# A change to a kernel

A Trainium2 kernel in raw Bass. Each change is traced through the code before it is run; then its result is given, and at the end why.

## The inputs

From the reference program:

~~~python
kernel_name = 'mk_decoder_postln_d2_seqx_r8_19b94d'
~~~

The reference program's inputs, by name, type and shape:

~~~text
x: float32 [16, 128, 128]
ctx_1024: float32 [16, 128, 128]
pos_S2: int32 [128]
mask_BxS2_ik0: int32 [16, 128]
L0_attn_Wq: float32 [128, 128]
L0_attn_bq: float32 [128]
L0_attn_Wl: float32 [128, 32]
L0_attn_bl: float32 [32]
L0_attn_Wk: float32 [32, 128]
L0_attn_bk: float32 [128]
L0_attn_Wv: float32 [32, 128]
L0_attn_bv: float32 [128]
L0_attn_Wo: float32 [128, 128]
L0_attn_bo: float32 [128]
L0_xattn_wq: float32 [128, 128]
L0_xattn_wk: float32 [128, 128]
L0_xattn_wv: float32 [128, 128]
L0_xattn_wo_w: float32 [128, 128]
L0_xattn_wo_b: float32 [128]
L0_ffn_attention_mask: float32 [4, 1, 512, 512]
L0_ffn_position_ids: int32 [4, 512]
L0_ffn_router_w: float32 [128, 1]
L0_ffn_router_b: float32 [1]
L0_ffn_wq: float32 [128, 128]
L0_ffn_wk: float32 [128, 128]
L0_ffn_wv: float32 [128, 128]
L0_ffn_wo: float32 [128, 128]
L0_ffn_w1: float32 [128, 512]
L0_ffn_w2: float32 [512, 128]
L0_ffn_ln1: float32 [128]
L0_ffn_ln2: float32 [128]
L1_attn_adaptive_scale: float32 [16]
L1_attn_Wq: float32 [1024, 128]
L1_attn_bq: float32 [1024]
L1_attn_Wk: float32 [1024, 128]
L1_attn_bk: float32 [1024]
L1_attn_Wv: float32 [1024, 128]
L1_attn_bv: float32 [1024]
L1_attn_Wo: float32 [128, 1024]
L1_attn_bo: float32 [128]
L1_attn_gamma: float32 [128]
L1_attn_beta: float32 [128]
L1_xattn_Wq: float32 [128, 128]
L1_xattn_bq: float32 [128]
L1_xattn_Wk: float32 [128, 128]
L1_xattn_bk: float32 [128]
L1_xattn_Wv: float32 [128, 128]
L1_xattn_bv: float32 [128]
L1_xattn_Wp: float32 [128, 128]
L1_xattn_bp: float32 [128]
L1_ffn_wf: float32 [128, 128]
L1_ffn_uf: float32 [128, 128]
L1_ffn_bf: float32 [128]
L1_ffn_wi: float32 [128, 128]
L1_ffn_ui: float32 [128, 128]
L1_ffn_bi: float32 [128]
L1_ffn_wc: float32 [128, 128]
L1_ffn_uc: float32 [128, 128]
L1_ffn_bc: float32 [128]
L1_ffn_wo: float32 [128, 128]
L1_ffn_uo: float32 [128, 128]
L1_ffn_bo: float32 [128]
L1_ffn_in_c: float32 [128]
~~~

## The kernel

This version passes the check below. Parts that the changes do not touch are left out, as marked.

~~~python
from contextlib import ExitStack
import concourse.bass as bass
import numpy as np
from concourse import mybir
ALU = mybir.AluOpType
ACT = mybir.ActivationFunctionType
AX = mybir.AxisListType
F32 = mybir.dt.float32
BF16 = mybir.dt.bfloat16
I32 = mybir.dt.int32
B, S, D = 16, 128, 128
H = 16
# ... lines 13 to 71 left out
PACKS = {"first": FIRST, "second": SECOND, "late": LATE, "last": LAST, "constants": CONSTANTS}
# ... lines 73 to 75 left out
def width(entries):
    return sum(entry[-1] for entry in entries)
def setup_small_heads(nc, ps, sb, packs, X, dram):
    S_ps, PT_ps, O_ps, M_ps = ps
    with ExitStack() as ctx:
# ... lines 81 to 90 left out
        def _(sp):
# ... lines 92 to 94 left out
            sp.dma_start(packs["second"][:], dram["second"]).then_inc(loaded, 16)
# ... lines 96 to 108 left out
        def _(pe):
# ... lines 110 to 116 left out
            nc.tensor.matmul(O_ps[:, 0:D], sb["spread"][:, 0:D], sb["a_o"][:], start=True, stop=True)\
                .then_inc(products_a, 1)
        @block.vector
        def _(dve):
# ... lines 121 to 192 left out
            nc.vector.tensor_scalar(sb["spread"][:, 0:D], sb["ones"][:], sb["a_vb"][:], None, ALU.mult)\
# ... lines 194 to 205 left out
def small_head_attention(nc, block, ctx, name, banks, sb, X, stages, own_outputs=None, later_loads=None, late_loaded=None,
                         layer=None):
    N = B * len(stages)
    steps, routes = own_outputs is not None, late_loaded is not None
# ... lines 210 to 222 left out
    def front(b):
        before = sum(B if "rope" in w else B // 2 for w in stages[:b // B])
        return before + (b % B if roped(b) else b % B // 2)
    def plain_fronts(b):
        return sum(B // 2 for w in stages[:b // B] if "rope" not in w) + (0 if roped(b) else b % B // 2)
    def rope_fronts(b):
        return sum(B for w in stages[:b // B] if "rope" in w) + (b % B if roped(b) else 0)
# ... lines 230 to 239 left out
    def turned(t):
        return banks[:, 0, 0:S] if routes and t >= N else xr_ps
    def gathered(t):
        return banks[:, 1, 0:TOP] if routes and t >= N else O_ps[:, 0:TOP]
# ... lines 244 to 264 left out
    if steps or routes:
# ... lines 266 to 269 left out
    if routes:
        rank_products, weight_ready, compared, rank_step, chosen_done, chosen_ready, scaled = (
            sem(n) for n in ("rank_products", "weight_ready", "compared", "rank_step", "chosen_done",
                             "chosen_ready", "scaled"))
    slots_of = range(-8, N + (8 if routes else 7))
    def has(b):
        return 0 <= b < N
    def routed(b):
        return routes and N - B <= b < N
    def ranked(t):
        return sum(min(max(t - 6 - (N - B) + 1 - k, 0), B) for k in range(3))
    @block.sync
    def _(sp):
# ... lines 283 to 288 left out
        def slot(t):
# ... lines 290 to 306 left out
        for t in slots_of:
            slot(t)
    @block.tensor
    def _(pe):
# ... lines 311 to 344 left out
        def values(b):
# ... lines 346 to 418 left out
            pe.wait_ge(rank_step, 2 * z + 2)
            nc.tensor.matmul(gathered(t), X[:, z, :], sb["sel"][:, z, :], start=True, stop=True).then_inc(chosen_done, 1)
        def slot(t):
            i, o, n, y, zx, zg = t - 1, t - 2, t - 3, t - 4, t - 5, t - 6
            even = t % 2 == 0
            if t == N - B:
                after(pe, late_loaded, 16 * LATE_LOADS if routes else 0)
            for g in range(2):
                if has(t) and g:
                    causal_mask(t, g, S_ps, "causal", max_ready)
                if has(i) and g:
                    causal_mask(i, g, T_ps, "causal_t", exp_ready)
                if has(t):
                    scores(t, g)
                if has(i):
# ... lines 434 to 439 stand in the diff
                    pe.wait_ge(ont_ready, y + 1)
                    after(pe, y_ready, y)
                if routed(t - 7):
                    pe.wait_ge(weight_ready, t - 7 - (N - B) + 1)
                if routed(t - 8):
                    pe.wait_ge(compared, 2 * (t - 8 - (N - B)) + 4)
                if routed(t - 9):
                    pe.wait_ge(rank_step, 2 * (t - 9 - (N - B)) + 1)
                if has(n):
                    pe.wait_ge(o_ready, n + 1)
                    for u in range(2):
                        last = nc.tensor.transpose(OT_ps[:, u * S:(u + 1) * S], sb["O"][:, u * S:(u + 1) * S],
                                                   sb["ident"][:])
                    last.then_inc(ot_done, 1)
                if routes:
                    ranking(t)
                if has(y):
                    nc.tensor.matmul(Y_ps, sb["ONT"][:], stage(y)["o"][:], start=True, stop=True).then_inc(out_done, 1)
                if has(t + 2) and even:
                    pe.wait_ge(xt_ready, min(t + 6, N - 2) // 2 + 1)
                    if steps:
                        after(pe, gates_ready, zg)
                    values_projected(t + 2)
                if has(t + 6) and roped(t + 6):
                    queries_and_keys(t + 6)
                if has(t + 5) and not roped(t + 5) and not even:
# ... lines 466 to 474 stand in the diff
                layer.tensor(pe, 0, "keys", 0, 1)
            if routes and t == N + 3:
                layer.tensor(pe, 0, "keys", 2, 3)
            if routes and t == N + 4:
                layer.tensor(pe, 0, "values", 0, 1)
            if routes and t == N + 5:
                layer.tensor(pe, 0, "values", 2, 3)
                layer.tensor(pe, 0, "biases")
            if routes and t == N + 6:
                layer.tensor(pe, 0, "attended")
            if routes and t == N + 7:
                layer.tensor(pe, 0, "projected")
            if routed(t - 9):
                pe.wait_ge(chosen_ready, t - 9 - (N - B) + 1)
            if has(o):
# ... lines 490 to 493 left out
                values(o)
# ... lines 495 to 519 left out
        for t in slots_of:
            slot(t)
        if routes:
            pe.wait_ge(chosen_ready, B)
    @block.scalar
    def _(act):
# ... lines 526 to 554 left out
        def chosen_out(z):
            act.wait_ge(chosen_done, z + 1)
            nc.scalar.activation(sb["xsT"][:, z * TOP:(z + 1) * TOP], gathered(z + 8 + N - B), ACT.Copy).then_inc(chosen_ready, 1)
# ... lines 558 to 562 left out
            if at == 1:
                act.wait_ge(scaled, 1)
                nc.scalar.activation(sb["c_qkv"][:], sb["c_qkv"][:], ACT.Identity, scale=sb["c_ln1"][:])
            if at == 2:
                nc.scalar.activation(sb["c_w1"][:], sb["c_w1"][:], ACT.Identity, scale=sb["c_ln2"][:])
            if at == 3:
                nc.scalar.activation(sb["c_w2"][:], sb["c_w2"][:], ACT.Copy, scale=0.5)
            if at == 4:
                nc.scalar.activation(sb["r_u"][:], sb["r_u"][:], ACT.Copy, scale=0.5)
            if at == 5:
                nc.scalar.activation(sb["r_uo"][:], sb["r_uo"][:], ACT.Copy, scale=0.5)
                nc.scalar.activation(sb["r_bf"][:], sb["r_bf0"][:], ACT.Copy, scale=0.5)
                nc.scalar.activation(sb["r_bi"][:], sb["r_bi0"][:], ACT.Copy, scale=0.5)
                nc.scalar.activation(sb["r_c0"][:], sb["r_c00"][:], ACT.Copy, scale=2.0)
        def slot(t):
            i, o, n, zx, zg = t - 1, t - 2, t - 3, t - 5, t - 6
# ... lines 579 to 584 stand in the diff
                act.wait_ge(v_done, (t + 2) // 2 + 1)
                nc.scalar.activation(
                    Vx[:, (t + 2) // 2 % 3, :, :].rearrange("p k (g s c) -> p (k g) s c", s=4, c=SLOT)[:, :, 0:4:3, 0:HD],
                    V_ps.rearrange("p (g s c) -> p g s c", s=2, c=HD), ACT.Copy).then_inc(v_ready, 1)
            if has(t + 4) and even and not roped(t + 4):
                high_parts(t + 4)
            if has(i):
                exps(i, 1)
            if has(o):
                act.wait_ge(pv_done, o + 1)
                after(act, ot_done, o)
                nc.scalar.activation(sb["O"][:], O_ps, ACT.Copy).then_inc(o_ready, 1)
# ... lines 597 to 604 stand in the diff
                act.wait_ge(ont_done, n + 1)
                after(act, out_done, n)
                if steps and has(zx):
                    act.wait_ge(xr_done, zx + 1)
                if routed(t - 8) and t < N:
                    act.wait_ge(chosen_done, t - 8 - (N - B) + 1)
                if routed(zx) and t < N:
                    act.wait_ge(xr_done, zx - (N - B) + 1)
                nc.scalar.activation(sb["ONT"][:], ONT_ps, ACT.Copy).then_inc(ont_ready, 1)
            if steps and has(zg):
                gates_out(zg)
            if steps and has(zx):
                act.wait_ge(xr_done, zx + 1)
                nc.scalar.activation(sb["xr"][:], xr_ps, ACT.Copy).then_inc(xr_ready, 1)
            if routed(zx):
                act.wait_ge(xr_done, zx - (N - B) + 1)
# ... lines 621 to 633 left out
            if routes:
                later_weights(t - (N - B + 4))
            if routes and t == N + 1:
                layer.scalar(act, 0, "spread biases")
            if routes and t == N + 3:
                layer.scalar(act, 0, "exps")
            if routes and t == N + 5:
                layer.scalar(act, 0, "biases")
        for t in slots_of:
            slot(t)
    @block.vector
    def _(dve):
# ... lines 646 to 662 left out
        def slot(t):
# ... lines 664 to 679 left out
            if routes and ranked(t) > ranked(t - 1):
# ... lines 681 to 703 left out
            if routes and t == N:
                layer.vector(dve, 0, "gather")
            if routes and t == N + 1:
                layer.vector(dve, 0, "rotate")
            if routes and t == N + 2:
                layer.vector(dve, 0, "keys", 0, 1)
            if routes and t == N + 3:
                layer.vector(dve, 0, "keys", 2, 3)
                layer.vector(dve, 0, "shifted")
            if routes and t == N + 4:
                layer.vector(dve, 0, "sums")
                layer.vector(dve, 0, "values", 0, 1)
            if routes and t == N + 5:
                layer.vector(dve, 0, "values", 2, 3)
                layer.vector(dve, 0, "attended")
            if routes and t == N + 7:
                layer.vector(dve, 0, "first sum")
# ... lines 721 to 746 left out
        if routes:
# ... lines 748 to 751 left out
        for t in slots_of:
            slot(t)
# ... lines 754 to 756 left out
    def _(pool):
        def normalise(b):
# ... lines 759 to 765 left out
            nc.gpsimd.tensor_tensor(sb["rstd"][:], sb["ve"][:], sb["mhalf"][:], ALU.pow).then_inc(rstd_ready, 1)
            pool.wait_ge(rstd_ready, b + 1)
            pool.wait_ge(nmean_ready, b + 1)
            nc.gpsimd.tensor_scalar(X[:, b % B, :], Ys[b % 2][:], sb["nmean"][:], sb["rstd"][:], ALU.add, ALU.mult)\
                .then_inc(x_new, 1)
        def slot(t):
            n, v = t - 3, t - 5
            if has(v):
                normalise(v)
# ... lines 775 to 810 left out
            if routes and t == N:
                layer.pool(pool, 0, "rstd")
            if routes and t == N + 5:
                layer.pool(pool, 0, "early sum")
            if routes and t == N + 6:
                layer.pool(pool, 0, "biases")
            if routes and t == N + 7:
                layer.pool(pool, 0, "rstd2")
                layer.pool(pool, 0, "scaled")
        for t in slots_of:
            slot(t)
# ... lines 822 to 830 left out
class RoutedLayer:
    def __init__(self, nc, ctx, ps_all, sb, X):
        self.nc, self.sb, self.X, self.ps_all = nc, sb, X, ps_all
        self.ev, self.nth = [], None
        for tile in range(NT):
            ev, self.nth = counted(
                nc, ctx, f"tile{tile}",
                tensor="gathered_act gathered_dve dense_mask k0 k1 k2 k3 v0 v1 v2 v3 attended_t projected x1n_t "
                       "hidden ff scattered0 scattered1",
                scalar="u_ready tokens_sb selT_ready exps attended_sb x1n_sb hidden_sb0 hidden_sb1 tanhs0 tanhs1 "
                       "normed_act",
                pool="rstd v_early rstd2 scaled_x rstd_ln0 rstd_ln1",
                vector="cs_prod cs_ready wsel slot_w factor squares square_sum mean_square "
                       "mask_prod mask_ready qkv_ready rot_sin rot_cos roped k0_prod k0_sum k1_prod k1_sum k2_prod "
                       "k2_sum k3_prod k3_sum masked row_max shifted row_sum row_inv v0_prod v1_prod v2_prod v3_prod "
                       "v_late v_fours v_twos v_sum attended x1 squares2 square_sum2 mean_square2 x1n cubed0 cubed1 "
                       "inner0 inner1 gated0 gated1 x2 spread_x2 y0 stats0 var0 y1 shift stats1 var1 normed_dve")
            self.ev.append(ev)
        self.once, self.nth_once = counted(nc, ctx, "once", tensor="biases", scalar="biases_spread biases_sb",
# ... lines 850 to 854 left out
        self.spread = big[:, 1920:2944].rearrange("p (b d) -> p b d", b=NB)
# ... lines 856 to 867 left out
    def tensor(self, pe, tile, step, *parts):
        nc, sb, ev, nth, rows = self.nc, self.sb, self.ev[tile], self.nth, self.rows(tile)
        a, b = self.banks(tile, step not in ("gather", "mask", "keys", "values"))
        sel = sb["sel"][:, self.batches(tile), :].rearrange("p b r -> p (b r)")
        if step == "gather":
# ... lines 873 to 886 left out
        if step in ("keys", "values"):
# ... lines 888 to 892 left out
            for part in parts:
                if step == "keys" and part >= 2:
                    pe.wait_ge(ev[f"k{part - 2}_prod"], nth[f"k{part - 2}_prod"])
                if step == "values" and part < 2:
                    pe.wait_ge(ev[f"k{part + 2}_prod"], nth[f"k{part + 2}_prod"])
                if step == "values" and part >= 2:
# ... lines 899 to 911 left out
        if step == "normed":
            pe.wait_ge(ev["x1n"], nth["x1n"])
            nc.tensor.transpose(a[:, 256:384], sb["attended"][:, rows], sb["ident"][:]).then_inc(ev["x1n_t"], 1)
        if step == "hidden":
# ... lines 916 to 919 left out
            last.then_inc(ev["hidden"], 1)
        if step == "second":
# ... lines 922 to 927 left out
        if step == "scatter":
            for c in parts:
                pe.wait_ge(ev["spread_x2"], nth["spread_x2"])
                if c == 1 and tile == 1:
                    pe.wait_ge(ev["y0"], nth["y0"])
                nc.tensor.matmul((a, b)[c], sb["selT"][:, rows], self.spread[:, 4 * c:4 * c + 4, :].rearrange("p b d -> p (b d)"),
                                 start=True, stop=True).then_inc(ev[f"scattered{c}"], 1)
        if step == "biases":
            pe.wait_ge(self.once["biases_spread"], self.nth_once["biases_spread"])
            bank = self.ps_all[:, 3, :]
            for c in range(PAIRS):
                nc.tensor.matmul(bank[:, 0:D], sb["spread"][:, c * D:(c + 1) * D], sb["d_o"][:, c * D:(c + 1) * D],
                                 start=(c == 0), stop=(c == PAIRS - 1))
            nc.tensor.matmul(bank[:, D:2 * D], sb["xT"][:, 1, :], sb["e_o"][:], start=True, stop=True)\
                .then_inc(self.once["biases"], 1)
    def normalised(self, eng, b):
        if b % 4 == 0:
# ... lines 945 to 952 stand in the diff
        a, b = self.banks(tile, step not in ("gather",))
        if step == "gather":
            act.wait_ge(ev["gathered_act"], nth["gathered_act"])
            nc.scalar.activation(sb["umask"][:, rows], a[:, 128:256], ACT.Copy).then_inc(ev["u_ready"], 1)
            nc.scalar.activation(sb["tokens"][:, tile, :], a[:, 0:128], ACT.Copy).then_inc(ev["tokens_sb"], 1)
            nc.scalar.activation(sb["selT"][:, rows], a[:, 256:384], ACT.Copy).then_inc(ev["selT_ready"], 1)
        if step == "exps":
            act.wait_ge(ev["shifted"], nth["shifted"])
            att = sb["att"][:, tile * H:(tile + 1) * H, :]
            nc.scalar.activation(att, att, ACT.Exp).then_inc(ev["exps"], 1)
        if step == "attended":
            act.wait_ge(ev["attended_t"], nth["attended_t"])
            nc.scalar.activation(sb["fT"][:, rows], a[:, 0:128], ACT.Copy).then_inc(ev["attended_sb"], 1)
        if step == "normed":
            act.wait_ge(ev["x1n_t"], nth["x1n_t"])
            nc.scalar.activation(sb["x1nT"][:, rows], a[:, 256:384], ACT.Copy).then_inc(ev["x1n_sb"], 1)
        if step == "hidden":
            act.wait_ge(ev["hidden"], nth["hidden"])
            for half, part in enumerate(self.HALVES):
                nc.scalar.activation(self.hid[:, part], b[:, part], ACT.Copy).then_inc(ev[f"hidden_sb{half}"], 1)
        if step == "tanhs":
            for half, part in enumerate(self.HALVES):
                act.wait_ge(ev[f"inner{half}"], nth[f"inner{half}"])
                nc.scalar.activation(self.gate[:, part], self.gate[:, part], ACT.Tanh, scale=GELU_C)\
                    .then_inc(ev[f"tanhs{half}"], 1)
        if step == "normalise":
            act.wait_ge(ev["shift"], nth["shift"])
            for k in range(4):
                at = tile * NB + k
                last = nc.scalar.activation(self.X[:, at, :], self.y[:, k, :], ACT.Identity,
                                            bias=sb["nshift"][:, at:at + 1], scale=sb["ln16"][:, at:at + 1])
            last.then_inc(ev["normed_act"], 1)
        if step == "spread biases":
            nc.scalar.activation(sb["d_qs"][:], sb["d_as"][:], ACT.Copy, scale=float(HW) ** -0.5)
            for c in range(PAIRS):
                nc.scalar.activation(sb["spread"][:, c * D:(c + 1) * D], sb["ones"][:], ACT.Identity,
                                     scale=sb["d_vb"][:, c:c + 1])
            nc.scalar.activation(sb["xT"][:, 1, :], sb["ones"][:], ACT.Identity, scale=sb["e_bv"][:])\
                .then_inc(self.once["biases_spread"], 1)
        if step == "biases":
            act.wait_ge(self.once["biases"], self.nth_once["biases"])
            nc.scalar.activation(sb["d_bias"][:], self.ps_all[:, 3, 0:D], ACT.Copy)
            nc.scalar.activation(sb["e_bias"][:], self.ps_all[:, 3, D:2 * D], ACT.Copy).then_inc(self.once["biases_sb"], 1)
    def pool(self, pool, tile, step):
        nc, sb, ev, nth = self.nc, self.sb, self.ev[tile], self.nth
        if step == "rstd":
            pool.wait_ge(ev["mean_square"], nth["mean_square"])
            nc.gpsimd.tensor_tensor(sb["rms"][:, tile:tile + 1], sb["ss"][:, tile:tile + 1], sb["mhalf"][:], ALU.pow)\
                .then_inc(ev["rstd"], 1)
        if step == "scaled":
            pool.wait_ge(ev["factor"], nth["factor"])
            if tile == 1:
                pool.wait_ge(self.ev[0]["y1"], nth["y1"])
            nc.gpsimd.tensor_tensor(self.scaled, self.X[:, self.batches(tile), :],
                                    bc(sb["factor"][:, self.batches(tile)], 2, D), ALU.mult).then_inc(ev["scaled_x"], 1)
        if step == "early sum":
            keys = self.keys[tile]
            pool.wait_ge(ev["v1_prod"], nth["v1_prod"])
            nc.gpsimd.tensor_tensor(keys[:, 0:4, :], keys[:, 0:4, :], keys[:, 4:8, :], ALU.add).then_inc(ev["v_early"], 1)
        if step == "rstd2":
            pool.wait_ge(ev["mean_square2"], nth["mean_square2"])
            nc.gpsimd.tensor_tensor(sb["rms2"][:, tile:tile + 1], sb["ss2"][:, tile:tile + 1], sb["mhalf"][:], ALU.pow)\
                .then_inc(ev["rstd2"], 1)
        if step in ("rstd of 0", "rstd of 1"):
            c = int(step[-1])
            pool.wait_ge(ev[f"var{c}"], nth[f"var{c}"])
            nc.gpsimd.tensor_tensor(sb["ln16"][:, self.batches(tile, c)], sb["ve16"][:, self.batches(tile, c)],
                                    sb["mhalf"][:].to_broadcast([128, 4]), ALU.pow).then_inc(ev[f"rstd_ln{c}"], 1)
        if step == "key mask":
            key_mask = sb["kmask"][:].rearrange("p b k -> p (b k)")
            nc.gpsimd.tensor_copy(key_mask, key_mask.bitcast(I32)).then_inc(self.once["key_mask"], 1)
        if step == "biases":
            pool.wait_ge(self.once["biases_sb"], self.nth_once["biases_sb"])
            nc.gpsimd.tensor_tensor(sb["d_bias"][:], sb["d_bias"][:], sb["d_bo"][:], ALU.add).then_inc(self.once["d_bias"], 1)
            nc.gpsimd.tensor_tensor(sb["e_bias"][:], sb["e_bias"][:], sb["e_bp"][:], ALU.add)
            nc.gpsimd.tensor_tensor(sb["d_qbs"][:], sb["d_qb"][:], sb["d_qs"][:], ALU.mult)\
                .then_inc(self.once["later_biases"], 1)
    def vector(self, dve, tile, step, *parts):
        nc, sb, ev, nth, rows = self.nc, self.sb, self.ev[tile], self.nth, self.rows(tile)
        a, b = self.banks(tile, step not in ("gather", "rotate", "keys", "values"))
        keys, att = self.keys[tile], sb["att"][:, tile * H:(tile + 1) * H, :]
        qkv, roped, rot = sb["qkv"][:, tile, :], sb["roped"][:, tile, :], sb["rot"][:, tile, :]
        cs, x1, one = sb["cs"][:, tile, :], sb["x1"][:, tile, :], slice(tile, tile + 1)
        rmax, rsum = sb["rmax"][:, tile * H:(tile + 1) * H], sb["rsum32"][:, tile * H:(tile + 1) * H]
        def tt(out, x, y, op, done):
            nc.vector.tensor_tensor(out, x, y, op).then_inc(ev[done], 1)
        def total(out, in_, done, op=ALU.add):
            nc.vector.tensor_reduce(out, in_, op=op, axis=AX.X).then_inc(ev[done], 1)
        if step == "gather":
# ... lines 1042 to 1060 left out
        if step == "rotate":
# ... lines 1062 to 1066 left out
            dve.wait_ge(ev["rstd"], nth["rstd"])
# ... lines 1068 to 1102 left out
        if step == "values":
# ... lines 1104 to 1124 left out
        if step == "first sum":
            dve.wait_ge(ev["projected"], nth["projected"])
            tt(x1, b[:, 128:256], sb["tokens"][:, tile, :], ALU.add, "x1")
            dve.wait_ge(ev["x1"], nth["x1"])
            tt(sb["sq"][:, tile, :], x1, x1, ALU.mult, "squares2")
# ... lines 1130 to 1134 left out
        if step == "normed":
            dve.wait_ge(ev["rstd2"], nth["rstd2"])
            nc.vector.tensor_scalar(sb["attended"][:, rows], x1, sb["rms2"][:, one], None, ALU.mult).then_inc(ev["x1n"], 1)
# ... lines 1138 to 1154 left out
        if step == "second sum":
            dve.wait_ge(ev["ff"], nth["ff"])
            tt(x1, a[:, 0:D], x1, ALU.add, "x2")
        if step == "spread":
            dve.wait_ge(ev["x2"], nth["x2"])
# ... lines 1160 to 1162 left out
            tt(self.spread, bc(x1, 1, NB), bc(sb["slot_w"][:, tile, :], 2, D), ALU.mult, "spread_x2")
        if step in ("sum of 0", "sum of 1"):
# ... lines 1165 to 1171 left out
        if step in ("moments of 0", "moments of 1"):
# ... lines 1173 to 1189 left out
        if step == "normalise":
# ... lines 1191 to 1196 left out
def wide_head_attention(nc, block, ctx, ps, sb, X, layer):
# ... lines 1198 to 1201 left out
    def sem(what):
        return ctx.enter_context(nc.semaphore(f"wide_{what}"))
    xt_done, xt_ready = sem("xt_done"), sem("xt_ready")
    q_done, q_ready, k_done, k_ready = sem("q_done"), sem("q_ready"), sem("k_done"), sem("k_ready")
    v_done, v_ready = sem("v_done"), sem("v_ready")
    s_done, max_ready, sub_ready, exp_ready = sem("s_done"), sem("max_ready"), sem("sub_ready"), sem("exp_ready")
    sum_ready, inv_ready, p_ready = sem("sum_ready"), sem("inv_ready"), sem("p_ready")
    pt_done, pt_ready, pv_done, o_ready = sem("pt_done"), sem("pt_ready"), sem("pv_done"), sem("o_ready")
    out_done, xb_ready, y_ready = sem("out_done"), sem("xb_ready"), sem("y_ready")
    var1_ready, rstd1_ready, yn_ready, y2_ready = (
        sem("var1_ready"), sem("rstd1_ready"), sem("yn_ready"), sem("y2_ready"))
    var2_ready, rstd2_ready = sem("var2_ready"), sem("rstd2_ready")
    x_new, pool_step = sem("x_new"), sem("pool_step")
    HP = PAIRS // 2
    keys = sb["KW"][:, :, :, 0, :]
    values_sb = sb["VW"][:].rearrange("p r w -> p (r w)")[:, 0:2 * PAIRS * 2 * HW]\
# ... lines 1218 to 1233 stand in the diff
            after(pe, sub_ready, 2 * b + u)
            for a in range(HP):
                for e in range(2):
                    rows = slice(e * HW, (e + 1) * HW)
                    last = nc.tensor.matmul(S_ps[:, e, a * S:(a + 1) * S], sb["QW"][rows, p, HP * u + a, :],
                                            keys[rows, p, HP * u + a, :], start=True, stop=True)
            last.then_inc(s_done, 1)
        def transpose_probs(b, u):
            pe.wait_ge(p_ready, 2 * b + u + 1)
            after(pe, pt_ready, 2 * b + u)
            for h in range(UH):
                last = nc.tensor.transpose(PT_ps[:, h // 4, (h % 4) * S:(h % 4 + 1) * S],
                                           sb["P"][:, u, h, :], sb["ident"][:])
            last.then_inc(pt_done, 1)
        def values(b, u, p):
            pe.wait_ge(pt_ready, 2 * b + u + 1)
            pe.wait_ge(v_ready, 2 * b + u + 1)
            after(pe, o_ready, 2 * b + u)
            for a in range(HP):
                for e in range(2):
                    last = nc.tensor.matmul(O_ps[e * HW:(e + 1) * HW, a * S:(a + 1) * S],
                                            values_sb[:, p, HP * u + a, e * HW:(e + 1) * HW],
                                            sb["PT"][:, u, HP * e + a, :], start=True, stop=True)
            last.then_inc(pv_done, 1)
        def project(weight, n, q, c, bank, done):
            for e in range(HP):
                pair = HP * c + e
                last = nc.tensor.matmul(bank[:, e * S:(e + 1) * S], weight[:, pair * 128:(pair + 1) * 128],
                                        sb["xT"][:, q, :], start=True, stop=True)
            last.then_inc(done, 1)
        def slot(i):
            p = i % 2
            q = 1 - p
# ... lines 1267 to 1283 stand in the diff
                after(pe, y_ready, z)
                pe.wait_ge(o_ready, 2 * z + 2)
                for c in range(PAIRS):
                    last = nc.tensor.matmul(bank_b[:, 0:D], sb["OT"][:, c // HP, (c % HP) * S:(c % HP + 1) * S],
                                            sb["d_o"][:, c * D:(c + 1) * D], start=(c == 0), stop=(c == PAIRS - 1))
                last.then_inc(out_done, 1)
            if has(n):
                if has(r):
                    pe.wait_ge(v_ready, 2 * r + 2)
                layer.late_bank_free(pe, i)
                project(sb["d_k"], n, q, 0, bank_c, k_done)
            if has(r):
                transpose_probs(r, 1)
# ... lines 1297 to 1302 stand in the diff
                values(r, 0, q)
            if has(n):
                scores(n, 0, q)
            if has(i):
                if has(n):
                    pe.wait_ge(q_ready, 2 * n + 2)
                else:
                    pe.wait_ge(y_ready, i - 1)
                nc.tensor.matmul(bank_b[:], sb["xT"][:, p, :], sb["d_v"][:, 0:512], start=True, stop=True)\
                    .then_inc(v_done, 1)
                if has(n):
                    pe.wait_ge(k_ready, 2 * n + 1)
                else:
                    pe.wait_ge(v_ready, 2 * i)
                nc.tensor.matmul(bank_c[:], sb["xT"][:, p, :], sb["d_v"][:, 512:1024], start=True, stop=True)\
                    .then_inc(v_done, 1)
            if has(i):
# ... lines 1320 to 1325 stand in the diff
            if has(r):
# ... lines 1327 to 1346 stand in the diff
        def exps(b, u):
            act.wait_ge(sub_ready, 2 * b + u + 1)
            nc.scalar.activation(sb["P"][:, u, :, :], sb["P"][:, u, :, :], ACT.Exp).then_inc(exp_ready, 1)
        def probs_out(b, u):
            act.wait_ge(pt_done, 2 * b + u + 1)
            after(act, pv_done, 2 * b + u - 1)
            nc.scalar.activation(sb["PT"][:, u, :, :].rearrange("p h q -> p (h q)"),
                                 PT_ps[:].rearrange("p a c -> p (a c)"), ACT.Copy).then_inc(pt_ready, 1)
        def queries_out(n, q, c):
            act.wait_ge(q_done, 2 * n + c + 1)
            after(act, s_done, 2 * (n - 2) + c + 1)
            for e in range(HP):
                pair = HP * c + e
                last = nc.scalar.activation(sb["QW"][:, q, pair, :], (bank_a, bank_b)[c][:, e * S:(e + 1) * S],
                                            ACT.Identity,
                                            bias=sb["d_qbs"][:, pair:pair + 1], scale=sb["d_qs"][:, pair:pair + 1])
            last.then_inc(q_ready, 1)
        def values_out(b, p, c):
            act.wait_ge(v_done, 2 * b + c + 1)
            after(act, pv_done, 2 * (b - 2) + c + 1)
            nc.scalar.activation(values_sb[:, p, c * HP:(c + 1) * HP, :].rearrange("p a w -> p (a w)"),
                                 (bank_b, bank_c)[c], ACT.Copy).then_inc(v_ready, 1)
        def output_out(b, u):
            act.wait_ge(pv_done, 2 * b + u + 1)
            after(act, out_done, b)
            nc.scalar.activation(sb["OT"][:, u, :], O_ps[:], ACT.Copy).then_inc(o_ready, 1)
        def slot(i):
            p = i % 2
            b, n, r = i + LEAD, i + 1, i - 1
# ... lines 1376 to 1385 stand in the diff
                queries_out(n, 1 - p, 1)
            if has(i):
                exps(i, 1)
            if has(r):
                output_out(r, 0)
            if has(i):
                values_out(i, p, 0)
                values_out(i, p, 1)
                probs_out(i, 0)
            if i == 2:
                layer.scalar(act, 1, "tanhs")
            if has(b):
                act.wait_ge(xt_done, b + 1)
                after(act, v_done, 2 * i + 2)
                nc.scalar.activation(sb["xT"][:, p, :], bank_a[:, 0:S], ACT.Copy).then_inc(xt_ready, 1)
            if has(n):
                exps(n, 0)
            if has(r):
                output_out(r, 1)
            if i == -1:
# ... lines 1406 to 1419 stand in the diff
        layer.vector(dve, 0, "gated")
        layer.vector(dve, 1, "keys", 1)
        layer.vector(dve, 0, "second sum")
        layer.vector(dve, 0, "spread")
        layer.vector(dve, 1, "keys", 2)
        layer.vector(dve, 0, "sum of 0")
        layer.vector(dve, 0, "moments of 0")
        layer.vector(dve, 0, "sum of 1")
        layer.vector(dve, 0, "shift")
        layer.vector(dve, 0, "moments of 1")
        layer.vector(dve, 1, "keys", 3)
        layer.vector(dve, 1, "shifted")
        layer.vector(dve, 0, "normalise")
        layer.vector(dve, 1, "sums")
        layer.vector(dve, 1, "values", 0, 1, 2, 3)
# ... lines 1435 to 1450 left out
        def keys_out(n, q, c):
            dve.wait_ge(k_done, 2 * n + c + 1)
            after(dve, s_done, 2 * (n - 2) + c + 1)
            pairs = slice(c * HP, (c + 1) * HP)
            nc.vector.tensor_tensor(keys[:, q, pairs, :], (bank_c, bank_a)[c].rearrange("p (a k) -> p a k", a=HP),
                                    bc(sb["d_kb"][:, pairs], 2, S), ALU.add).then_inc(k_ready, 1)
        def slot(i):
            p = i % 2
            n, z = i + 1, i - LAG
            if has(i):
                inverse_sums(i, 0)
            if i == 0:
                layer.vector(dve, 1, "first sum")
            if i == 2:
                layer.vector(dve, 1, "gate")
# ... lines 1466 to 1478 stand in the diff
                dve.wait_ge(xb_ready, z + 1)
                after(dve, yn_ready, z)
                nc.vector.tensor_tensor(sb["Y"][:], bank_b[:, 0:D], sb["XB"][:, p, :], ALU.add).then_inc(y_ready, 1)
                dve.wait_ge(y_ready, z + 1)
# ... lines 1483 to 1491 stand in the diff
                dve.wait_ge(rstd1_ready, z + 1)
                after(dve, y2_ready, z)
                nc.vector.tensor_scalar(sb["YN"][:], sb["Y"][:], sb["mv"][:, 0:1], sb["rstd"][:],
                                        ALU.subtract, ALU.mult).then_inc(yn_ready, 1)
            if has(n):
                keys_out(n, 1 - p, 0)
                keys_out(n, 1 - p, 1)
            if i == -1:
                layer.vector(dve, 1, "attended")
            if has(i):
# ... lines 1502 to 1509 stand in the diff
                nc.vector.drain()
                nc.vector.bn_aggr(sb["mv2"][:], sb["bn2"][:]).then_inc(var2_ready, 1)
            if has(n):
                shift(n, 0)
            if has(z):
                dve.wait_ge(rstd2_ready, z + 1)
                nc.vector.tensor_scalar(X[:, z, :], sb["Y2"][:], sb["mv2"][:, 0:1], sb["rstd2"][:],
                                        ALU.subtract, ALU.mult).then_inc(x_new, 1)
        for i in range(-LEAD, B + LAG):
            slot(i)
    @block.gpsimd
    def _(pool):
        layer.pool(pool, 1, "rstd")
        layer.pool(pool, 0, "rstd of 0")
        layer.pool(pool, 0, "rstd of 1")
        layer.pool(pool, 1, "early sum")
        pool.wait_ge(layer.once["d_bias"], layer.nth_once["d_bias"])
        def normalise(b, u):
            pool.wait_ge(inv_ready, 2 * b + u + 1)
            nc.gpsimd.tensor_tensor(sb["P"][:, u, :, :], sb["P"][:, u, :, :], bc(sb["rinv"][:, u, :], 2, S),
                                    ALU.mult).then_inc(p_ready, 1)
        def rstd(z, k, var, mv, out, ready):
            pool.wait_ge(var, z + 1)
            nc.gpsimd.tensor_tensor(sb["ve"][:], sb[mv][:, 1:2], sb["eps"][:], ALU.add).then_inc(pool_step, 1)
            pool.wait_ge(pool_step, 3 * z + k)
            nc.gpsimd.tensor_tensor(sb[out][:], sb["ve"][:], sb["mhalf"][:], ALU.pow).then_inc(ready, 1)
        def slot(i):
            p = i % 2
            r, z = i - 1, i - LAG
            if has(i):
# ... lines 1540 to 1547 stand in the diff
                after(pool, x_new, z)
                nc.gpsimd.tensor_tensor(sb["Y2"][:], sb["YN"][:], sb["gamma"][:], ALU.mult).then_inc(pool_step, 1)
                pool.wait_ge(pool_step, 3 * z + 2)
                nc.gpsimd.tensor_tensor(sb["Y2"][:], sb["Y2"][:], sb["XG"][:, p, :], ALU.add)\
                    .then_inc(y2_ready, 1)
            if has(r):
                after(pool, y_ready, r - 1)
                after(pool, y2_ready, r - 1)
                nc.gpsimd.tensor_tensor(sb["XB"][:, 1 - p, :], X[:, r, :], sb["d_bias"][:], ALU.add)\
                    .then_inc(xb_ready, 1)
                nc.gpsimd.tensor_tensor(sb["XG"][:, 1 - p, :], X[:, r, :], sb["beta"][:], ALU.add)
            if has(i):
# ... lines 1560 to 1568 stand in the diff
        for i in range(-LEAD, B + LAG):
            slot(i)
def recurrence_output(nc, bank, sb, X, hid, out):
    with ExitStack() as ctx:
        carried, carried_sb = (ctx.enter_context(nc.semaphore(f"rec_{n}")) for n in ("carried", "carried_sb"))
        tail = {n: ctx.enter_context(nc.semaphore(f"rec_{n}"))
                for n in ("pre", "act", "residual", "stats", "var", "rstd", "shift", "normed", "stored")}
        normed_by_vector = ctx.enter_context(nc.semaphore("rec_normed_by_vector"))
        block = ctx.enter_context(nc.Block())
        CH = 4
        BY_VECTOR = 2
        chunks = [slice(c * CH, (c + 1) * CH) for c in range(B // CH)]
        @block.tensor
        def _(pe):
            nc.tensor.matmul(bank[:, 0:D], sb["c2"][:], sb["r_uo"][:], start=True, stop=True).then_inc(carried, 1)
        @block.scalar
        def _(act):
# ... lines 1586 to 1588 left out
            for c in range(BY_VECTOR):
# ... lines 1590 to 1593 left out
                last.then_inc(tail["normed"], 1)
        @block.vector
        def _(dve):
# ... lines 1597 to 1602 left out
            def shift(c):
                dve.wait_ge(tail["rstd"], c + 1)
# ... lines 1605 to 1620 left out
            for c in range(BY_VECTOR, B // CH):
                dve.wait_ge(tail["rstd"], c + 1)
# ... lines 1623 to 1627 left out
        def _(pool):
            def rstd(c):
                pool.wait_ge(tail["var"], c + 1)
                nc.gpsimd.tensor_tensor(sb["ln16"][:, chunks[c]], sb["ve16"][:, chunks[c]],
                                        sb["mhalf"][:].to_broadcast([S, CH]), ALU.pow).then_inc(tail["rstd"], 1)
            for c, steps in enumerate(chunks):
# ... lines 1634 to 1636 left out
                if c >= 2:
                    rstd(c - 2)
            rstd(B // CH - 2)
            rstd(B // CH - 1)
        @block.sync
        def _(sp):
            for c, steps in enumerate(chunks):
                if c < BY_VECTOR:
                    sp.wait_ge(tail["normed"], c + 1)
# ... lines 1646 to 1649 left out
def decoder(nc, dram, out):
    with ExitStack() as ctx:
# ... lines 1652 to 1669 left out
        for name, shape in dict(
                a_k=[D, D], a_v=[D, D], a_kb=[D, 1], a_vb=[D, 1], a_bias=[S, D], b_qr=[D, D], b_kr=[D, D],
                e_bias=[S, D], pos=[D, S], ones=[128, 128], spread=[D, PAIRS * D], turns=[D, S + 4 * MB],
# ... lines 1673 to 1678 left out
                XB=[S, 2, D], Y=[S, D], YN=[S, D], bn=[S, 6], mv=[S, 2], ve=[S, 1], rstd=[S, 1],
# ... lines 1680 to 1688 left out
                vsum=[128, NT * D], attended=[128, NT * D], fT=[D, NT * 128], x1=[128, NT, D],
# ... lines 1690 to 1709 left out
        late_loaded = ctx.enter_context(nc.semaphore("late_loaded"))
# ... lines 1711 to 1730 left out
        layer = RoutedLayer(nc, ctx, banks, sb, X)
# ... lines 1732 to 1800 left out
~~~

## The check

Each version is built for the chip and then run in the instruction-level simulator with its race detector on. The run must end, and the outputs must be finite and agree with the reference within bounds. A version can fail by a data race, a semaphore race, a deadlock, NaN or inf, wrong values, a read of memory that it has not written, or a refusal by the build. The simulator fills memory that was never written with NaN and refuses most reads of bytes that still belong to an earlier tile.

## Change 1, to the kernel above

~~~diff
--- before.py
+++ after.py
@@ -434,6 +434,9 @@
                     shifted_scores(i, g)
                 if g == 1:
                     break
+                if routes and t == N:
+                    pe.wait_ge(chosen_ready, B // 2)
+                    layer.tensor(pe, 0, "gather")
                 if has(i):
                     pe.wait_ge(mt_ready, i + 1)
                 if has(y):
@@ -466,9 +469,6 @@
                     if steps:
                         after(pe, gates_ready, zg)
                     queries_and_keys(t + 5)
-            if routes and t == N:
-                pe.wait_ge(chosen_ready, B // 2)
-                layer.tensor(pe, 0, "gather")
             if routes and t == N + 1:
                 layer.tensor(pe, 0, "mask")
             if routes and t == N + 2:
@@ -579,6 +579,8 @@
             even = t % 2 == 0
             if has(i):
                 exps(i, 0)
+            if routes and t == N:
+                layer.scalar(act, 0, "gather")
             if has(t + 5) and not roped(t + 5) and not even:
                 queries_and_keys_out(t + 5)
             if has(t + 2) and even:
@@ -597,8 +599,6 @@
             if has(t):
                 act.wait_ge(mt_done, t + 1)
                 nc.scalar.activation(sb["mT"][:, t % 2, :], mT_ps, ACT.Copy).then_inc(mt_ready, 1)
-            if routes and t == N:
-                layer.scalar(act, 0, "gather")
             if routes and t == N + 6:
                 layer.scalar(act, 0, "attended")
             if has(n):
@@ -945,8 +945,8 @@
             done = "normed_act" if b % NB < 4 else "normed_dve"
             eng.wait_ge(self.ev[b // NB][done], self.nth[done])
     def late_bank_free(self, pe, slot):
-        if slot in (0, 1, 3, 4, 5):
-            done = {0: "x1", 1: "hidden_sb1", 3: "x2", 4: "y0", 5: "y1"}[slot]
+        if slot in (0, 1, 4, 5, 6):
+            done = {0: "x1", 1: "hidden_sb1", 4: "x2", 5: "y0", 6: "y1"}[slot]
             pe.wait_ge(self.ev[1][done], self.nth[done])
     def scalar(self, act, tile, step):
         nc, sb, ev, nth, rows = self.nc, self.sb, self.ev[tile], self.nth, self.rows(tile)
@@ -1218,16 +1218,15 @@
         .rearrange("p (r a w) -> p r a w", r=2, a=PAIRS)
     @block.tensor
     def _(pe):
+        layer.tensor(pe, 0, "normed")
         layer.tensor(pe, 1, "gather")
-        layer.tensor(pe, 0, "normed")
+        layer.tensor(pe, 0, "hidden")
         layer.tensor(pe, 1, "mask")
-        layer.tensor(pe, 0, "hidden")
         layer.tensor(pe, 1, "keys", 0, 1)
         layer.tensor(pe, 0, "second")
         layer.tensor(pe, 1, "keys", 2)
         layer.tensor(pe, 0, "scatter", 0, 1)
         layer.tensor(pe, 1, "keys", 3)
-        layer.tensor(pe, 1, "values", 0, 1)
         def scores(b, u, p):
             pe.wait_ge(q_ready, 2 * b + u + 1)
             pe.wait_ge(k_ready, 2 * b + u + 1)
@@ -1267,17 +1266,15 @@
             b, n, r, z = i + LEAD, i + 1, i - 1, i - LAG
             if has(i):
                 scores(i, 1, p)
+            if i == -1:
+                layer.tensor(pe, 1, "values", 0, 1)
             if has(n):
                 pe.wait_ge(xt_ready, n + 1)
                 project(sb["d_q"], n, q, 0, bank_a, q_done)
-            if i == -1:
-                layer.tensor(pe, 1, "values", 2, 3)
             if i == 0:
                 layer.tensor(pe, 1, "projected")
             if i == 1:
                 layer.tensor(pe, 1, "hidden")
-            if i == 3:
-                layer.tensor(pe, 1, "second")
             if has(z):
                 if has(r):
                     pe.wait_ge(v_ready, 2 * r + 1)
@@ -1297,6 +1294,8 @@
             if has(n):
                 after(pe, y_ready, i - 1)
                 project(sb["d_q"], n, q, 1, bank_b, q_done)
+                if i == -1:
+                    layer.tensor(pe, 1, "values", 2, 3)
                 pe.wait_ge(q_ready, 2 * n + 1)
                 project(sb["d_k"], n, q, 1, bank_a, k_done)
             if has(r):
@@ -1320,6 +1319,8 @@
                 transpose_probs(i, 0)
             if has(b):
                 layer.normalised(pe, b)
+                if b == 0:
+                    pe.wait_ge(layer.once["biases_sb"], layer.nth_once["biases_sb"])
                 if has(n):
                     pe.wait_ge(k_ready, 2 * n + 2)
                 nc.tensor.transpose(bank_a[:, 0:S], X[:, b, :], sb["ident"][:]).then_inc(xt_done, 1)
@@ -1327,20 +1328,22 @@
                 values(r, 1, q)
             if i == -1:
                 layer.tensor(pe, 1, "attended")
-            if i in (0, 3, 4):
+            if i in (0, 3, 4, 5):
                 pe.wait_ge(v_ready, 2 * i + 2)
             if i == 0:
                 layer.tensor(pe, 1, "normed")
             if i == 3:
+                layer.tensor(pe, 1, "second")
+            if i == 4:
                 layer.tensor(pe, 1, "scatter", 0)
-            if i == 4:
+            if i == 5:
                 layer.tensor(pe, 1, "scatter", 1)
         for i in range(-LEAD, B + LAG):
             slot(i)
     @block.scalar
     def _(act):
+        layer.scalar(act, 0, "normed")
         layer.scalar(act, 1, "gather")
-        layer.scalar(act, 0, "normed")
         layer.scalar(act, 0, "hidden")
         layer.scalar(act, 0, "tanhs")
         layer.scalar(act, 0, "normalise")
@@ -1376,10 +1379,10 @@
             if i == -1:
                 layer.scalar(act, 1, "exps")
                 act.wait_ge(layer.once["later_biases"], layer.nth_once["later_biases"])
+            if i == 1:
+                layer.scalar(act, 1, "hidden")
             if has(n):
                 queries_out(n, 1 - p, 0)
-            if i == 1:
-                layer.scalar(act, 1, "hidden")
             if has(r):
                 probs_out(r, 1)
             if has(n):
@@ -1406,14 +1409,14 @@
                 layer.scalar(act, 1, "attended")
             if i == 0:
                 layer.scalar(act, 1, "normed")
-            if i == 5:
+            if i == 6:
                 layer.scalar(act, 1, "normalise")
         for i in range(-LEAD, B + LAG):
             slot(i)
     @block.vector
     def _(dve):
+        layer.vector(dve, 0, "normed")
         layer.vector(dve, 1, "gather")
-        layer.vector(dve, 0, "normed")
         layer.vector(dve, 1, "rotate")
         layer.vector(dve, 0, "gate")
         layer.vector(dve, 1, "keys", 0)
@@ -1466,13 +1469,17 @@
             if i == 3:
                 layer.vector(dve, 1, "gated")
             if i == 4:
+                layer.vector(dve, 1, "second sum")
+                layer.vector(dve, 1, "spread")
+            if i == 5:
                 layer.vector(dve, 1, "sum of 0")
-            if i == 5:
+                layer.vector(dve, 1, "moments of 0")
+            if i == 6:
                 layer.vector(dve, 1, "sum of 1")
                 layer.vector(dve, 1, "shift")
-            if i == 6:
+            if i == 7:
                 layer.vector(dve, 1, "moments of 1")
-            if i == 7:
+            if i == 8:
                 layer.vector(dve, 1, "normalise")
             if has(z):
                 dve.wait_ge(out_done, z + 1)
@@ -1483,9 +1490,6 @@
                 nc.vector.bn_stats(sb["bn"][:], sb["Y"][:])
                 nc.vector.drain()
                 nc.vector.bn_aggr(sb["mv"][:], sb["bn"][:]).then_inc(var1_ready, 1)
-            if i == 3:
-                layer.vector(dve, 1, "second sum")
-                layer.vector(dve, 1, "spread")
             if has(i):
                 shift(i, 1)
             if has(z):
@@ -1502,8 +1506,6 @@
                 inverse_sums(i, 1)
             if i == 0:
                 layer.vector(dve, 1, "normed")
-            if i == 4:
-                layer.vector(dve, 1, "moments of 0")
             if has(z):
                 dve.wait_ge(y2_ready, z + 1)
                 nc.vector.bn_stats(sb["bn2"][:], sb["Y2"][:])
@@ -1540,8 +1542,6 @@
                 normalise(i, 0)
             if i == 0:
                 layer.pool(pool, 1, "rstd2")
-            if i == 5:
-                layer.pool(pool, 1, "rstd of 0")
             if has(z):
                 rstd(z, 1, var1_ready, "mv", "rstd", rstd1_ready)
                 pool.wait_ge(yn_ready, z + 1)
@@ -1560,9 +1560,11 @@
                 normalise(i, 1)
             if i == 1:
                 layer.pool(pool, 1, "scaled")
-            if i == 6:
+            if i == 5:
+                layer.pool(pool, 1, "rstd of 0")
+            if i == 7:
                 layer.pool(pool, 1, "rstd of 1")
-            if i == 8:
+            if i == 10:
                 layer.pool(pool, 0, "key mask")
             if has(z):
                 rstd(z, 3, var2_ready, "mv2", "rstd2", rstd2_ready)
~~~

### Trace

1. Hunks in order.
   - Small-head tensor slot: `layer.tensor(pe, 0, "gather")` at t == N moves from behind the g loop into its first pass, with `pe.wait_ge(chosen_ready, B // 2)`.
   - Small-head scalar slot: `layer.scalar(act, 0, "gather")` moves up behind `exps(i, 0)`.
   - `late_bank_free`: x2, y0, y1 move from slots 3, 4, 5 to 4, 5, 6.
   - Wide prelude, tensor: "normed" of tile 0 goes before "gather" of tile 1, "hidden" before "mask"; "values" 0, 1 leave the prelude.
   - Wide tensor slot: "values" 0, 1 at the front of slot -1; "values" 2, 3 after the second query projection; a `biases_sb` wait at b == 0; "second", scatter 0, scatter 1 at the ends of slots 3, 4, 5.
   - Wide scalar: "normed" first; "hidden" before `queries_out(n, 1 - p, 0)`; "normalise" from slot 5 to slot 6.
   - Wide vector: "normed" first; second sum and spread at 4, sum and moments of 0 at 5, sum of 1 and shift at 6, moments of 1 at 7, normalise at 8.
   - Wide pool: rstd of 0 late in 5, rstd of 1 at 7, key mask at 10.

2. Early gather. Does `chosen_ready` reach 8 in time? `gathered(z + 8 + N - B)` ties rank z to slot t = z + 8 + N - B, so z = 7 falls in slot N-1. Both its matmul and its `chosen_out` precede slot N's first half. The scalar copies wait on `gathered_act`; the `mt_ready` count that the tensor engine awaits in slot N is raised in scalar slot N-1, so the moved copies do not sit behind a later scalar item. The bank choice of `banks(0, False)` is left out; the bank overlap cannot be settled from the print.

3. Prelude order. All three engines put tile 0 "normed" first: vector gives `x1n`, tensor `x1n_t`, scalar `x1n_sb`. Its `rstd2` comes from the earlier pool step at N + 7. The order agrees on every queue and closes.

4. Values moved into slot -1. Vector issues "values" 0 to 3 in its prelude, so it blocks there until the tensor engine reaches them. Does the tensor engine need a later vector item first? Slot -2 transposes X[:, 0, :] after tile 0's `normed_act`, and vector's "shift" 0, which scalar's "normalise" awaits, is before its values. Scalar slot -1 needs `shifted` of tile 1, also before vector's values. Then tensor issues `values` 0, 1, the query projections, and `values` 2, 3 ahead of `pe.wait_ge(q_ready, 2 * n + 1)`. The first `keys_out` comes later in vector order and is awaited later. No cycle here.

5. Late bank. Scatter 1 of tile 1 waits for `y0`, and `late_bank_free` guards `bank_c`. New occupation: "second" ends slot 3 after `v_ready` 8, freed by x2 in slot 4; scatter 0 ends slot 4 after `v_ready` 10, freed by y0 in slot 5; scatter 1 ends slot 5 after `v_ready` 12, freed by y1 in slot 6. Vector runs second sum in 4, sum of 0 in 5, sum of 1 in 6, each before its `keys_out`. The table matches the moves.

6. Pool and vector chain. Vector slot 5 gives var0; pool late in slot 5 gives rstd_ln0; vector slot 6 can form the shift, scalar slot 6 can normalise steps 8 to 11. Vector slot 7 gives var1, pool slot 7 rstd_ln1, vector slot 8 normalises steps 12 to 15.

7. Who needs these results first? The tensor slot does `layer.normalised(pe, b)` with b = i + LEAD before `nc.tensor.transpose(bank_a[:, 0:S], X[:, b, :], ...)`. LEAD is set in a part left out, but the code pins it. With LEAD = 1, b equals n, and `pe.wait_ge(xt_ready, n + 1)` would precede the same slot's transpose of n, which could never run in the passing version. `sb["xT"]` is indexed with p = i % 2 for step b while the values of step i read that same p, so LEAD is even; two buffers, with step n = i + 1 still being read from the other one, allow only 2. So b = 8 falls at i = 6.

8. Which event is waited for? `self.spread` is 2944 - 1920 = 1024 columns viewed as NB by 128, so NB = 8. For b = 8: b % 4 == 0, b // NB = 1, b % NB = 0 < 4, hence `normed_act` of tile 1. That event is incremented only by `layer.scalar(act, 1, "normalise")`.

9. Scalar order in slot 6 from exps(6, 1) on, from the print: exps(6, 1), output_out(5, 0), values_out, probs_out(6, 0), then `if has(b): act.wait_ge(xt_done, b + 1)`, which is `xt_done` >= 9, then xT out, exps(7, 0), output_out(5, 1), and only then `if i == 6: layer.scalar(act, 1, "normalise")`. `xt_done` rises once per transposed step, so slots -2 to 5 give b = 0 to 7 and the value 8. The ninth increment is the transpose of X[:, 8, :].

10. Can that transpose run? The tensor queue stands at `normed_act` of tile 1, whose increment is behind the scalar queue's wait for `xt_done` 9. Each side's increment lies behind the other's wait. Before the change, normalise ended slot 5, ahead of scalar slot 6's wait; the shift by one slot crosses it. No other instruction increments either semaphore in the printed lines.

11. Vector half: b = 12 falls at i = 10, and vector normalises at slot 8, so that half would have been in time. Key mask at pool slot 10 only moves work later; its first reader is left out.

12. Weighing: the cycle of steps 9 and 10 holds on every schedule. The relocated early gather and values could conflict in a bank through left-out mappings, but no printed line shows it. The forecast is that the run stops at wide slot 6, tensor waiting on `normed_act`, scalar on `xt_done`.

Verdict before the run: it deadlocks (chance of passing: 3 in 100).

### Result

The version deadlocked.

~~~text
DeadlockException: Deadlock detected!
simulate(): machine quiescent with 9 timeline(s) still parked — deadlock:
  Core 0: PE waits for ACT, ACT waits for PE.
  Core 0: PE is stuck at I-6958 (EventSemaphore, just before kernel.py:1326): tile1_scalar_events (Sem117) is 10 and must be >= 11. ACT I-8193 (Activation, kernel.py:982) would add 1, but comes 8 instructions after I-8182, where ACT is stuck.
  Core 0: ACT is stuck at I-8182 (EventSemaphore, just before kernel.py:1403): wide_xt_done (Sem170) is 8 and must be >= 9. PE I-6959 (Matmult, kernel.py:1326) would add 1, but comes 1 instruction after I-6958, where PE is stuck; 7 more instructions would add to it.
  Core 0: SP is stuck at I-9792 (EventSemaphore, just before kernel.py:286): barrier_Pool_Activation_PE_DVE_SP_release (Sem97) is 0 and must be >= 1. PL I-9795 (EventSemaphore, just before kernel.py:791) would add 4, but comes 130 instructions after I-9559, where PL is stuck; 2 more instructions would add to it.
  Core 0: PL is stuck at I-9559 (TensorTensor, kernel.py:1531): wide_inv_ready (Sem183) is 14 and must be >= 15. DVE I-8988 (Reciprocal, kernel.py:1453) would add 1, but comes 2 instructions after I-8985, where DVE is stuck; 17 more instructions would add to it.
  Core 0: DVE is stuck at I-8985 (TensorReduce, kernel.py:14
~~~

## Trying a fix

Steps 9 and 10 found it: PE at I-6958 needs `tile1_scalar_events` 11 and has 10; ACT at I-8182 needs `wide_xt_done` 9 and has 8. Slot 6's "normalise" must precede the `xt_done` wait. Placing it there keeps the later slot; `shift` comes early in vector slot 6.

~~~diff
--- before.py
+++ after.py
@@ -1398,4 +1398,6 @@
             if i == 2:
                 layer.scalar(act, 1, "tanhs")
+            if i == 6:
+                layer.scalar(act, 1, "normalise")
             if has(b):
                 act.wait_ge(xt_done, b + 1)
@@ -1410,6 +1412,4 @@
             if i == 0:
                 layer.scalar(act, 1, "normed")
-            if i == 6:
-                layer.scalar(act, 1, "normalise")
         for i in range(-LEAD, B + LAG):
             slot(i)
~~~

The scalar queue now raises `normed_act` before waiting for `xt_done` 9. Its earlier items in slot 6 need tensor work issued before the transpose of step 8, and the vector queue had already reached `inv_ready` 15, past `shift`. The increments per event stay the same. What remains is a fault that the stop hid, such as the later key mask with its reader left out, or an ordering in slots 7 to 10; neither shows in the printed lines. Chance of passing: 86 in 100.

The patched version passed the check.

The run confirms that the deadlock is gone and that nothing later in the run failed; the patched version was not run on a chip. The patch cures the fault and keeps slot 6. The `xT` copy and `exps(n, 0)` of that slot now queue behind `shift`. The end of scalar slot 5, where the passing kernel had it, might be another place; that was not run. The forecast's "had already reached `inv_ready` 15" is false: `inv_ready` was 14, with DVE stuck before its next increment. That increment belongs to step 7, so DVE stood at the start of vector slot 7, and "past `shift`" holds.

## Why change 1 failed

The deciding rule is that each queue runs in order, so an increment that another queue needs must stand ahead of any wait on its own queue that only that other queue can end, when that other queue can end it only after it has received the increment. It comes from the code's in-order waits and the message. In the passing kernel `normalise` ended scalar slot 5, ahead of slot 6's wait for `xt_done`.

A chip would be harmed too: the Trainium skill's hang-debugging page lists unsatisfiable semaphore waits as a cause of kernel hangs. The hang was not run on a chip.

The trace in hindsight. The trace's forecast was right. Steps 8 to 10 decided it. Step 10 is false in "No other instruction increments either semaphore": ten earlier scalar events had already raised `tile1_scalar_events`, and eight transposes had raised `xt_done`; the true fact is that no remaining increment is reachable. Step 2 rests on left-out call sites for the ranks' matmul and `chosen_out`, and leaves the bank mapping open. Step 7 infers the left-out `LEAD` as 2. The message agrees: `xt_done` 9 fixes b = 8, and `inv_ready` 14, both halves of steps 0 to 6, puts the stop at slot 6. The patched version keeps the early gather, the relocated values and the new `late_bank_free` table, so the simulator accepts them there; that settles nothing about the chip.

To carry over. When a layer step is moved one pipeline slot later on an in-order queue, find the first consumer of its event and check that the moved call still precedes the wait on its own queue that this consumer must satisfy.
